# Graph network with edge-type weighted aggregation, attribute means and gated MLP

A Trainium2 kernel in raw Bass, and a series of changes to it. Each change is traced through the code, then its result is given.

With 12,500 nodes of 128 features, 400,000 edges of 96 attributes and a hidden width of 256, the kernel walks NS = 125 superblocks of 3,200 edges, each as 25 columns in NQ = 5 groups of Q = 5. The first loop sums edge attributes by source on the tensor engine and scatter-adds them into five DRAM tables, while it also looks up one weight per edge and writes normalised, projected node features to `feats_d`. In the second phase the scalar engine writes source indices into `idx_a`, gpsimd gathers feature rows into `gath`, the vector engine builds `onehot`, and the tensor engine sums into `bank[4]`, which is flushed into `acc`. Two superblocks behind (`LAG = 2`), `net` runs the node network for one tile of TN = 100 nodes, and the scalar engine's `between` hook writes the next superblock's indices inside it. Counted semaphores carry every order between engines and DMAs, and a flag in `general` selects a slower branch when the destinations do not fit the moving window.

## The inputs

The reference program's inputs, by name, type and shape:

~~~text
x: float32 [12500, 128]
src: int32 [400000]
dst: int32 [400000]
edge_attr_96: float32 [400000, 96]
edge_type_201: int32 [400000]
L0_gnn_weight: float32 [128, 128]
L0_gnn_alpha: float32 [201, 1]
L0_gnn_bias: float32 [128]
L1_gnn_u: float32 [16, 64]
L1_gnn_W1: float32 [224, 256]
L1_gnn_b1: float32 [256]
L1_gnn_W2: float32 [256, 256]
L1_gnn_b2: float32 [256]
L1_gnn_Wa: float32 [256, 1]
L1_gnn_ba: float32 [1]
L1_gnn_W3: float32 [384, 256]
L1_gnn_b3: float32 [256]
L1_gnn_W4: float32 [256, 128]
L1_gnn_b4: float32 [128]
~~~

## The kernel

This version passes the check below.

~~~python
import concourse.bass as bass
from concourse import mybir
from contextlib import ExitStack
def gnn_program(nc, x, src, dst, edge_attr_96, edge_type_201, L0_gnn_weight, L0_gnn_alpha, L0_gnn_bias,
                L1_gnn_W1, L1_gnn_b1, L1_gnn_W2, L1_gnn_b2, L1_gnn_Wa, L1_gnn_ba,
                L1_gnn_W3, L1_gnn_b3, L1_gnn_W4, L1_gnn_b4, out):
    fp32, bf16, i32 = mybir.dt.float32, mybir.dt.bfloat16, mybir.dt.int32
    ALU, ACT, AX = mybir.AluOpType, mybir.ActivationFunctionType, mybir.AxisListType
    ds = bass.ds
    N, D = x.shape
    E, FE = edge_attr_96.shape
    R1 = L0_gnn_alpha.shape[0]
    HID = L1_gnn_W1.shape[1]
    T = (E - N) // 2
    P = 128
    J = 25
    Q = 5
    SB = P * J
    NS = E // SB
    NQ = J // Q
    TN = N // NS
    FC = FE + 1
    NT = 99 * P
    W = 128
    WG = 512
    NWG = 25
    AC = NWG * WG
    LAG = 2
    assert NS * SB == E and NS * TN == N and NT >= N + P and AC >= N + W and Q * NQ == J
    MH = HID // P
    EPS = 1e-5
    ctx = ExitStack()
    with ctx:
        def sb(name, shape, dt=fp32):
            return ctx.enter_context(nc.sbuf_tensor(name, shape, dt))
        def sem(name):
            return ctx.enter_context(nc.semaphore(name))
        tables = [nc.dram_tensor(f"attr_sums_{k}", (NT, FC), fp32) for k in range(Q)]
        feats_d = nc.dram_tensor("feats_d", (N, D), fp32)
        vswap_d = nc.dram_tensor("vswap_d", (E,), fp32)
        ident = sb("ident", [P, P])
        identb = sb("identb", [P, P], bf16)
        later = sb("later", [P, P])
        iota_f = sb("iota_f", [P, WG])
        spare_row = sb("spare_row", [P, 1])
        alpha_row = sb("alpha_row", [P, R1])
        w0 = sb("w0", [D, D])
        bias0 = sb("bias0", [D, 1])
        w1x = sb("w1x", [P, HID])
        w1a = sb("w1a", [FE, HID])
        w2 = sb("w2", [P, MH, HID])
        wa = sb("wa", [P, MH])
        wab = sb("wab", [P, MH, P])
        w3 = sb("w3", [P, 1 + MH, HID])
        w4 = sb("w4", [P, MH, D])
        b1 = sb("b1", [P, MH])
        b2 = sb("b2", [P, MH])
        b3 = sb("b3", [P, MH])
        b4 = sb("b4", [P, 1])
        ba = sb("ba", [P, 1])
        src_all = sb("src_all", [P, (NS + 1) * J], i32)
        dst_then_v = sb("dst_then_v", [P, NS * J], i32)
        type_then_vswap = sb("type_then_vswap", [P, NS * J], i32)
        dst_all, v_all = dst_then_v[:, :], dst_then_v[:, :].bitcast(fp32)
        type_all, vswap_all = type_then_vswap[:, :], type_then_vswap[:, :].bitcast(fp32)
        dstrel_all = sb("dstrel_all", [P, NS * J])
        base_i = sb("base_i", [P, NS], i32)
        tile_end = sb("tile_end", [P, NS])
        late = sb("late", [P, NS])
        over = sb("over", [P, 4])
        worst = sb("worst", [P, 1])
        worst1 = sb("worst1", [1, 1])
        general = sb("general", [1, 1], i32)
        acc = sb("acc", [P, AC])
        attr = sb("attr", [P, J, FC])
        stage = sb("stage", [P, J, FC])
        same = sb("same", [P, Q, P])
        later_n = sb("later_n", [P, J])
        src_i2 = sb("src_i2", [P, 2, J], i32)
        src_hl = sb("src_hl", [P, 2, J], bf16)
        src_f = sb("src_f", [P, J])
        src_off = sb("src_off", [P, J])
        pick = sb("pick", [P, J])
        idx_b = sb("idx_b", [P, J], i32)
        type_f = sb("type_f", [P, J])
        v_t = sb("v_t", [P, J])
        junk = sb("junk", [P, Q, R1], bf16)
        x_t = sb("x_t", [TN, D])
        bn6 = sb("bn6", [TN, 6])
        mv = sb("mv", [TN, 2])
        var_eps = sb("var_eps", [TN, 1])
        std = sb("std", [TN, 1])
        rstd = sb("rstd", [TN, 1])
        nbias = sb("nbias", [TN, 1])
        h_t = sb("h_t", [TN, D])
        hT = sb("hT", [D, TN])
        f_t = sb("f_t", [TN, D])
        gath = sb("gath", [P, J, D])
        onehot = sb("onehot", [P, Q, WG])
        idx_a = sb("idx_a", [P, J], i32)
        rel_t = sb("rel_t", [P, J])
        alp_t = sb("alp_t", [P, J])
        tab_t = sb("tab_t", [TN, Q, FC])
        acc_t = sb("acc_t", [P, TN])
        x1_t = sb("x1_t", [TN, D])
        asum = sb("asum", [TN, FC])
        cnt1 = sb("cnt1", [TN, 1])
        rcnt = sb("rcnt", [TN, 1])
        agg_t = sb("agg_t", [TN, FE])
        aT = sb("aT", [FE, TN])
        z1 = sb("z1", [P, MH, TN])
        z2 = sb("z2", [P, MH, TN])
        att = sb("att", [P, TN])
        h2 = sb("h2", [P, MH, TN])
        z3 = sb("z3", [P, MH, TN])
        yT = sb("yT", [P, TN])
        y_t = sb("y_t", [TN, D])
        bank = [ctx.enter_context(nc.psum_tensor(f"bank{k}", [P, 512], fp32)) for k in range(8)]
        PART_END = {0: 3, 3: Q}
        def ring5(b, k, n):
            return bank[b][:, k * P:k * P + n] if k < 3 else bank[b + 1][:, (k - 3) * P:(k - 3) * P + n]
        s_edges = sem("s_edges")
        s_wts = sem("s_wts")
        s_zero = sem("s_zero")
        s_const = sem("s_const")
        s_prep = sem("s_prep")
        s_dstrel = sem("s_dstrel")
        s_over = sem("s_over")
        s_worst = sem("s_worst")
        s_general = sem("s_general")
        s_attr = [sem(f"s_attr{q}") for q in range(NQ)]
        s_meta = sem("s_meta")
        s_metaf = sem("s_metaf")
        s_row = sem("s_row")
        s_same = sem("s_same")
        s_sum = sem("s_sum")
        s_stage = sem("s_stage")
        s_pick = sem("s_pick")
        s_idx = sem("s_idx")
        s_tab = [sem(f"s_tab{k}") for k in range(Q)]
        s_type = sem("s_type")
        s_look = sem("s_look")
        s_v = sem("s_v")
        s_vst = sem("s_vst")
        s_x = sem("s_x")
        s_bn = sem("s_bn")
        s_std = sem("s_std")
        s_norm = sem("s_norm")
        s_h = sem("s_h")
        s_hp = sem("s_hp")
        s_hT = sem("s_hT")
        s_fp = sem("s_fp")
        s_f = sem("s_f")
        s_fst = sem("s_fst")
        s_ffree = sem("s_ffree")
        s_vsw = sem("s_vsw")
        s_idxa = sem("s_idxa")
        s_gath = [sem(f"s_gath{j}") for j in range(J)]
        s_alp = sem("s_alp")
        s_oh = sem("s_oh")
        s_mm = sem("s_mm")
        s_flush = sem("s_flush")
        g_oh = sem("g_oh")
        g_mm = sem("g_mm")
        g_rel = sem("g_rel")
        g_flush = sem("g_flush")
        s_tload = sem("s_tload")
        s_acct = sem("s_acct")
        s_accp = sem("s_accp")
        s_x1 = sem("s_x1")
        s_nrm2 = sem("s_nrm2")
        s_std2 = sem("s_std2")
        s_h1 = sem("s_h1")
        s_agg = sem("s_agg")
        s_tp = sem("s_tp")
        s_tT = sem("s_tT")
        s_z1p = sem("s_z1p")
        s_z1 = sem("s_z1")
        s_z2p = sem("s_z2p")
        s_z2 = sem("s_z2")
        s_lp = sem("s_lp")
        s_att = sem("s_att")
        s_h2 = sem("s_h2")
        s_z3p = sem("s_z3p")
        s_z3 = sem("s_z3")
        s_yp = sem("s_yp")
        s_yT = sem("s_yT")
        s_yt = sem("s_yt")
        s_y = sem("s_y")
        s_out = sem("s_out")
        s_yfree = sem("s_yfree")
        N_EDGES = 64
        block = ctx.enter_context(nc.Block())
        @block.sync
        def _(sp):
            v = lambda a: a.rearrange("(s p j) -> p s j", p=P, j=J)
            all3 = lambda t: t.rearrange("p (s j) -> p s j", j=J)
            sp.dma_start(all3(src_all[:, 0:NS * J]), v(src)).then_inc(s_edges, 16)
            sp.dma_start(all3(type_all), v(edge_type_201)).then_inc(s_edges, 16)
            sp.dma_start(all3(dst_all), v(dst)).then_inc(s_edges, 16)
            with nc.allow_non_contiguous_dma(reason="one index per superblock"):
                sp.dma_start(base_i[:, :], bass.AP(dst.tensor, 0, [[0, P], [SB, NS], [1, 1]])).then_inc(s_edges, 16)
            attr_v = edge_attr_96.rearrange("(s p j) f -> s p j f", p=P, j=J)
            x_v = x.rearrange("(t n) f -> t n f", n=TN)
            feats_v = feats_d.rearrange("(t n) f -> t n f", n=TN)
            def loads_b(s, first=False):
                for q in range(NQ):
                    if not first:
                        sp.wait_ge(s_sum, J + J * (s - 1) + Q * (q + 1))
                    sp.dma_start(attr[:, q * Q:(q + 1) * Q, 0:FE], attr_v[ds(s, 1), :, q * Q:(q + 1) * Q, :].rearrange(
                        "o p j f -> (o p) j f")).then_inc(s_attr[q], 16)
                    if q == 0:
                        sp.wait_ge(s_h, 1 + s)
                        sp.dma_start(x_t[:, :], x_v[ds(s, 1), :, :].rearrange("o n f -> (o n) f")).then_inc(s_x, 16)
            def store_f(s):
                sp.wait_ge(s_f, s + 2)
                sp.dma_start(feats_v[ds(s, 1), :, :].rearrange("o n f -> (o n) f"), f_t[:, :]).then_inc(s_fst, 16)
                sp.wait_ge(s_fst, 16 * (s + 1))
                sp.sem_inc(s_ffree, 1)
            def store_v(s, p0, p1, shift):
                sp.wait_ge(s_v, s + 1)
                dest = vswap_d[ds(s * SB + p0 * J + shift, (p1 - p0) * J)].rearrange("(p j) -> p j", j=J)
                sp.dma_start(dest, v_all[p0:p1, ds(s * J, J)]).then_inc(s_vst, 16)
            sp.sem_inc(s_ffree, 1)
            sp.wait_ge(s_h, 1)
            loads_b(0, first=True)
            cut1, cut2 = T // SB, 2 * T // SB
            pc1, pc2 = (T - cut1 * SB) // J, (2 * T - cut2 * SB) // J
            assert cut1 * SB + pc1 * J == T and cut2 * SB + pc2 * J == 2 * T
            spans = [(0, cut1, [(0, P, T)]), (cut1, cut1 + 1, [(0, pc1, T), (pc1, P, -T)]),
                     (cut1 + 1, cut2, [(0, P, -T)]), (cut2, cut2 + 1, [(0, pc2, -T), (pc2, P, 0)]),
                     (cut2 + 1, NS, [(0, P, 0)])]
            n_vst = 0
            for lo, hi, parts in spans:
                n_vst += (hi - lo) * len(parts)
                with sp.Fori(lo, hi if hi < NS else NS - 1) as s:
                    loads_b(s + 1)
                    store_f(s)
                    for p0, p1, shift in parts:
                        store_v(s, p0, p1, shift)
            store_f(NS - 1)
            store_v(NS - 1, 0, P, 0)
            sp.wait_ge(s_vst, 16 * n_vst)
            sp.dma_start(all3(vswap_all), v(vswap_d)).then_inc(s_vsw, 16)
            for k in range(Q):
                sp.wait_ge(s_tab[k], 16 * NQ + 16 * NS * NQ)
            sp.sem_inc(s_yfree, 1)
            with sp.Fori(0, NS) as t:
                sp.wait_ge(s_y, t + 1)
                sp.dma_start(x_t[:, :], x_v[ds(t, 1), :, :].rearrange("o n f -> (o n) f")).then_inc(s_tload, 16)
                for k in range(Q):
                    sp.dma_start(tab_t[:, k, :], tables[k][ds(t * TN, TN), :]).then_inc(s_tload, 16)
                sp.wait_ge(s_y, t + 2)
                sp.dma_start(out[ds(t * TN, TN), :], y_t[:, :]).then_inc(s_out, 16)
                sp.wait_ge(s_out, 16 * (t + 1))
                sp.sem_inc(s_yfree, 1)
            sp.wait_ge(s_out, 16 * NS)
        @block.gpsimd
        def _(gp):
            gp.memset(ident[:, :], 0.0).then_inc(s_const, 1)
            gp.memset(later[:, :], 1.0).then_inc(s_const, 1)
            gp.wait_ge(s_const, 2)
            gp.affine_select(out=ident[:, :], in_=ident[:, :], compare_op=ALU.not_equal, fill=1.0, base=0,
                             pattern=[[-1, P]], channel_multiplier=1).then_inc(s_const, 1)
            gp.affine_select(out=later[:, :], in_=later[:, :], compare_op=ALU.is_ge, fill=0.0, base=0,
                             pattern=[[1, P]], channel_multiplier=-1).then_inc(s_const, 1)
            gp.iota(iota_f[:, :], pattern=[[1, WG]], base=0, channel_multiplier=0,
                    allow_small_or_imprecise_dtypes=True).then_inc(s_const, 1)
            gp.iota(spare_row[:, :], pattern=[[0, 1]], base=N, channel_multiplier=1,
                    allow_small_or_imprecise_dtypes=True).then_inc(s_const, 1)
            gp.iota(tile_end[:, :], pattern=[[TN, NS]], base=TN * (1 - LAG), channel_multiplier=0,
                    allow_small_or_imprecise_dtypes=True).then_inc(s_const, 1)
            gp.wait_ge(s_zero, 1)
            rows = NT // P
            for n in range(NQ):
                a0, a1 = n * rows // NQ, (n + 1) * rows // NQ
                for k in range(Q):
                    if n:
                        gp.wait_ge(s_tab[k], 16 * n)
                    gp.dma_start(tables[k].rearrange("(p a) f -> p (a f)", p=P)[:, a0 * FC:a1 * FC],
                                 acc[:, 0:(a1 - a0) * FC]).then_inc(s_tab[k], 16)
            with gp.Fori(0, NS) as s:
                for q in range(NQ):
                    gp.wait_ge(s_idx, NQ * s + q + 1)
                    gp.nop(nofuse=True)
                    for k in range(Q):
                        j = q * Q + k
                        gp.wait_ge(s_tab[k], 16 * NQ + 16 * (NQ * s + q))
                        gp.nop(nofuse=True)
                        gp.indirect_dma_start(tables[k][:, :], bass.IndirectOffsetOnAxis(ap=idx_b[:, j:j + 1], axis=0),
                                              stage[:, j, :], None, compute_op=ALU.add).then_inc(s_tab[k], 16)
            gp.wait_ge(s_fst, 16 * NS)
            gp.nop(nofuse=True)
            with gp.Fori(0, NS) as s:
                for q in range(NQ):
                    gp.wait_ge(s_idxa, NQ * s + q + 1)
                    gp.nop(nofuse=True)
                    for k in range(Q):
                        j = q * Q + k
                        gp.indirect_dma_start(gath[:, j, :], None, feats_d[:, :],
                                              bass.IndirectOffsetOnAxis(ap=idx_a[:, j:j + 1], axis=0)
                                              ).then_inc(s_gath[j], 16)
        @block.tensor
        def _(pe):
            pe.sem_inc(s_sum, J)
            pe.sem_inc(s_mm, J)
            pe.wait_ge(s_prep, 1)
            pe.wait_ge(s_wts, 16 * N_WTS)
            pe.wait_ge(s_over, 6)
            nc.tensor.matmul(bank[7][0:1, 0:P], worst[:, :], ident[:, :], start=True, stop=True).then_inc(s_worst, 1)
            def rows(s, q):
                for k in range(Q):
                    j = q * Q + k
                    if j == 0:
                        pe.wait_ge(s_meta, s + 1)
                    if k in PART_END:
                        pe.wait_ge(s_same, J * s + q * Q + PART_END[k])
                    for half in range(2):
                        last = nc.tensor.matmul(ring5(0, k, P), src_hl[:, half, j:j + 1].to_broadcast([P, P]),
                                                identb[:, :], start=half == 0, stop=half == 1)
                    last.then_inc(s_row, 1)
            rows(0, 0)
            with pe.Fori(0, NS) as s:
                for q in range(NQ):
                    pe.wait_ge(s_attr[q], 16 * (s + 1))
                    for k in range(Q):
                        j = q * Q + k
                        pe.wait_ge(s_same, Q + J * s + j + 1)
                        if k in PART_END:
                            pe.wait_ge(s_stage, J * s + q * Q + PART_END[k])
                        ps = ring5(2, k, FC)
                        nc.tensor.matmul(ps, same[:, k, :], attr[:, j, :], start=True, stop=True).then_inc(s_sum, 1)
                    if q < NQ - 1:
                        rows(s, q + 1)
                    else:
                        rows(s + 1, 0)
                    if q == 2:
                        pe.wait_ge(s_h, s + 2)
                        nc.tensor.transpose(bank[5][:, 0:TN], h_t[:, :], ident[0:TN, 0:TN]).then_inc(s_hp, 1)
                    if q == 3:
                        pe.wait_ge(s_hT, s + 1)
                        pe.wait_ge(s_f, s + 1)
                        nc.tensor.matmul(bank[6][0:TN, 0:D], hT[:, :], w0[:, :], start=True, stop=True
                                         ).then_inc(s_fp, 1)
            def sums(s, q):
                for k in range(Q):
                    j = q * Q + k
                    if j == 0:
                        pe.wait_ge(s_flush, s + 1)
                    pe.wait_ge(s_gath[j], 16 * (s + 1))
                    pe.wait_ge(s_oh, J * s + j + 1)
                    nc.tensor.matmul(bank[4][:, 0:W], gath[:, j, :], onehot[:, k, 0:W],
                                     start=j == 0, stop=j == J - 1).then_inc(s_mm, 1)
            def net(t, part):
                if part == 0:
                    pe.wait_ge(s_acct, t + 1)
                    nc.tensor.transpose(bank[0][0:TN, 0:D], acc_t[:, :], ident[:, :]).then_inc(s_accp, 1)
                if part == 1:
                    pe.wait_ge(s_h1, t + 1)
                    nc.tensor.transpose(bank[0][:, 128:128 + TN], h_t[:, :], ident[0:TN, 0:TN])
                    pe.wait_ge(s_agg, 4 * (t + 1))
                    nc.tensor.transpose(bank[0][0:FE, 256:256 + TN], agg_t[:, :], ident[0:TN, 0:TN]).then_inc(s_tp, 1)
                    pe.wait_ge(s_tT, 2 * (t + 1))
                    for m in range(MH):
                        col = slice(m * P, (m + 1) * P)
                        nc.tensor.matmul(bank[1][:, m * P:m * P + TN], w1x[:, col], hT[:, :], start=True, stop=False)
                        last = nc.tensor.matmul(bank[1][:, m * P:m * P + TN], w1a[:, col], aT[:, :],
                                                start=False, stop=True)
                    last.then_inc(s_z1p, 1)
                if part == 2:
                    pe.wait_ge(s_z1, MH * (t + 1))
                    for m in range(MH):
                        for c in range(MH):
                            last = nc.tensor.matmul(bank[2][:, m * P:m * P + TN], w2[:, c, m * P:(m + 1) * P],
                                                    z1[:, c, :], start=c == 0, stop=c == MH - 1)
                    last.then_inc(s_z2p, 1)
                    pe.wait_ge(s_z2, MH * (t + 1))
                    for c in range(MH):
                        last = nc.tensor.matmul(bank[3][:, 0:TN], wab[:, c, :], z2[:, c, :],
                                                start=c == 0, stop=c == MH - 1)
                    last.then_inc(s_lp, 1)
                if part == 3:
                    pe.wait_ge(s_h2, t + 1)
                    for m in range(MH):
                        for c in range(1 + MH):
                            last = nc.tensor.matmul(bank[5][:, m * P:m * P + TN], w3[:, c, m * P:(m + 1) * P],
                                                    hT[:, :] if c == 0 else h2[:, c - 1, :],
                                                    start=c == 0, stop=c == MH)
                    last.then_inc(s_z3p, 1)
                    pe.wait_ge(s_z3, MH * (t + 1))
                    for c in range(MH):
                        last = nc.tensor.matmul(bank[6][:, 0:TN], w4[:, c, :], z3[:, c, :],
                                                start=c == 0, stop=c == MH - 1)
                    last.then_inc(s_yp, 1)
                if part == 4:
                    pe.wait_ge(s_yT, t + 1)
                    nc.tensor.transpose(bank[7][0:TN, 0:D], yT[:, :], ident[:, :]).then_inc(s_yt, 1)
            def superblock(s, with_net):
                for q in range(NQ):
                    sums(s, q)
                    if with_net:
                        net(s - LAG, q)
            def sums_general(s, w):
                n = s * NWG + w
                pe.wait_ge(g_flush, n + 1)
                for q in range(NQ):
                    pe.wait_ge(g_oh, n * NQ + q + 1)
                    for k in range(Q):
                        j = q * Q + k
                        last = nc.tensor.matmul(bank[4][:, 0:WG], gath[:, j, :], onehot[:, k, :],
                                                start=j == 0, stop=j == J - 1)
                    last.then_inc(g_mm, 1)
            pe.wait_ge(s_general, 1)
            flag = pe.value_load(general[0:1, 0:1], min_val=0, max_val=1)
            with pe.If(flag):
                with pe.Fori(0, NS) as s:
                    for j in range(J):
                        pe.wait_ge(s_gath[j], 16 * (s + 1))
                    pe.nop(nofuse=True)
                    with pe.Fori(0, NWG) as w:
                        sums_general(s, w)
                with pe.Fori(0, NS) as t:
                    for part in range(5):
                        net(t, part)
            with pe.Else():
                with pe.Fori(0, LAG) as s:
                    superblock(s, False)
                with pe.Fori(LAG, NS) as s:
                    superblock(s, True)
                with pe.Fori(NS - LAG, NS) as t:
                    for part in range(5):
                        net(t, part)
        @block.scalar
        def _(act):
            act.sem_inc(s_h, 1)
            act.sem_inc(s_f, 1)
            act.sem_inc(s_stage, Q)
            with nc.allow_non_contiguous_dma(reason="small parameter columns"):
                act.dma_start(alpha_row[:, :], bass.AP(L0_gnn_alpha.tensor, 0, [[0, P], [1, R1]])).then_inc(s_wts, 16)
                act.dma_start(w0[:, :], L0_gnn_weight).then_inc(s_wts, 16)
                act.dma_start(bias0[:, :], L0_gnn_bias.rearrange("(p o) -> p o", o=1)).then_inc(s_wts, 16)
                act.dma_start(w1x[:, :], L1_gnn_W1[0:D, :]).then_inc(s_wts, 16)
                act.dma_start(w1a[:, :], L1_gnn_W1[D:D + FE, :]).then_inc(s_wts, 16)
                act.dma_start(w2[:, :, :], L1_gnn_W2.rearrange("(c p) n -> p c n", p=P)).then_inc(s_wts, 16)
                act.dma_start(w3[:, :, :], L1_gnn_W3.rearrange("(c p) n -> p c n", p=P)).then_inc(s_wts, 16)
                act.dma_start(w4[:, :, :], L1_gnn_W4.rearrange("(c p) n -> p c n", p=P)).then_inc(s_wts, 16)
                act.dma_start(wa[:, :], L1_gnn_Wa.rearrange("(c p) o -> p (c o)", p=P)).then_inc(s_wts, 16)
                act.dma_start(b1[:, :], L1_gnn_b1.rearrange("(c p) -> p c", p=P)).then_inc(s_wts, 16)
                act.dma_start(b2[:, :], L1_gnn_b2.rearrange("(c p) -> p c", p=P)).then_inc(s_wts, 16)
                act.dma_start(b3[:, :], L1_gnn_b3.rearrange("(c p) -> p c", p=P)).then_inc(s_wts, 16)
                act.dma_start(b4[:, :], L1_gnn_b4.rearrange("(p o) -> p o", o=1)).then_inc(s_wts, 16)
                act.dma_start(ba[:, :], bass.AP(L1_gnn_ba.tensor, 0, [[0, P], [1, 1]])).then_inc(s_wts, 16)
            act.wait_ge(s_wts, 16 * N_WTS)
            with act.Fori(0, NS) as s:
                for q in range(NQ):
                    for k in range(Q):
                        j = q * Q + k
                        if k in PART_END:
                            act.wait_ge(s_sum, J + J * s + q * Q + PART_END[k])
                        act.wait_ge(s_tab[k], 16 * (NQ * s + q + 1))
                        nc.scalar.activation(stage[:, j, :], ring5(2, k, FC), ACT.Copy).then_inc(s_stage, 1)
                    if q == 0:
                        act.wait_ge(s_bn, 4 * s + 3)
                        nc.scalar.activation(std[:, :], var_eps[:, :], ACT.Sqrt).then_inc(s_std, 1)
                    if q == 1:
                        act.wait_ge(s_norm, s + 1)
                        nc.scalar.activation(h_t[:, :], x_t[:, :], ACT.Relu, bias=nbias[:, :], scale=rstd[:, :]
                                             ).then_inc(s_h, 1)
                    if q == 2:
                        act.wait_ge(s_hp, s + 1)
                        nc.scalar.activation(hT[:, :], bank[5][:, 0:TN], ACT.Copy).then_inc(s_hT, 1)
                    if q == 4:
                        act.wait_ge(s_fp, s + 1)
                        act.wait_ge(s_ffree, s + 1)
                        nc.scalar.activation(f_t[:, :], bank[6][0:TN, 0:D], ACT.Copy).then_inc(s_f, 1)
            def indices(s, q):
                act.wait_ge(s_mm, J * s + Q * (q + 1))
                nc.scalar.activation(idx_a[:, q * Q:(q + 1) * Q], src_all[:, ds(s * J + q * Q, Q)], ACT.Copy
                                     ).then_inc(s_idxa, 1)
            def net(t, between=lambda q: None):
                act.wait_ge(s_nrm2, 5 * t + 3)
                nc.scalar.activation(std[:, :], var_eps[:, :], ACT.Sqrt).then_inc(s_std2, 1)
                act.wait_ge(s_nrm2, 5 * (t + 1))
                nc.scalar.activation(h_t[:, :], x1_t[:, :], ACT.Relu, bias=nbias[:, :], scale=rstd[:, :]
                                     ).then_inc(s_h1, 1)
                act.wait_ge(s_tp, t + 1)
                nc.scalar.activation(hT[:, :], bank[0][:, 128:128 + TN], ACT.Copy).then_inc(s_tT, 1)
                nc.scalar.activation(aT[:, :], bank[0][0:FE, 256:256 + TN], ACT.Copy).then_inc(s_tT, 1)
                act.wait_ge(s_z1p, t + 1)
                for m in range(MH):
                    nc.scalar.activation(z1[:, m, :], bank[1][:, m * P:m * P + TN], ACT.Relu, bias=b1[:, m:m + 1]
                                         ).then_inc(s_z1, 1)
                between(0)
                act.wait_ge(s_z2p, t + 1)
                for m in range(MH):
                    nc.scalar.activation(z2[:, m, :], bank[2][:, m * P:m * P + TN], ACT.Identity, bias=b2[:, m:m + 1]
                                         ).then_inc(s_z2, 1)
                act.wait_ge(s_lp, t + 1)
                nc.scalar.activation(att[:, :], bank[3][:, 0:TN], ACT.Sigmoid, bias=ba[:, :]).then_inc(s_att, 1)
                between(1)
                act.wait_ge(s_z3p, t + 1)
                for m in range(MH):
                    nc.scalar.activation(z3[:, m, :], bank[5][:, m * P:m * P + TN], ACT.Relu, bias=b3[:, m:m + 1]
                                         ).then_inc(s_z3, 1)
                act.wait_ge(s_yp, t + 1)
                nc.scalar.activation(yT[:, :], bank[6][:, 0:TN], ACT.Identity, bias=b4[:, :]).then_inc(s_yT, 1)
                between(2)
                between(3)
                between(4)
            for q in range(NQ):
                indices(0, q)
            act.wait_ge(s_general, 1)
            flag = act.value_load(general[0:1, 0:1], min_val=0, max_val=1)
            with act.If(flag):
                with act.Fori(1, NS) as s:
                    for q in range(NQ):
                        indices(s, q)
                with act.Fori(0, NS) as t:
                    net(t)
            with act.Else():
                with act.Fori(0, LAG) as s:
                    for q in range(NQ):
                        indices(s + 1, q)
                with act.Fori(LAG, NS) as s:
                    net(s - LAG, lambda q: indices(s + 1, q))
                with act.Fori(NS - LAG, NS) as t:
                    net(t)
        @block.vector
        def _(dve):
            dve.sem_inc(s_same, Q)
            dve.sem_inc(s_look, 1)
            dve.sem_inc(s_flush, 1)
            nc.vector.memset(acc[:, :], 0.0).then_inc(s_zero, 1)
            nc.vector.memset(attr[:, :, FE:FC], 1.0)
            nc.vector.memset(src_all[:, NS * J:(NS + 1) * J], 0)
            dve.wait_ge(s_wts, 16 * N_WTS)
            nc.vector.memset(alpha_row[:, 0:1], 0.0)
            for c in range(MH):
                nc.vector.tensor_copy(wab[:, c, :], wa[:, c:c + 1].to_broadcast([P, P]))
            dve.wait_ge(s_const, 7)
            nc.vector.tensor_copy(identb[:, :], ident[:, :]).then_inc(s_prep, 1)
            dve.wait_ge(s_edges, N_EDGES)
            nc.vector.tensor_tensor(dstrel_all[:, :].rearrange("p (s j) -> p s j", j=J),
                                    dst_all.rearrange("p (s j) -> p s j", j=J),
                                    base_i[:, :].unsqueeze(2).to_broadcast([P, NS, J]), ALU.subtract
                                    ).then_inc(s_dstrel, 1)
            dve.wait_ge(s_dstrel, 1)
            nc.vector.tensor_reduce(over[:, 0:1], dstrel_all[:, :], AX.X, ALU.max).then_inc(s_over, 1)
            nc.vector.tensor_reduce(over[:, 1:2], dstrel_all[:, :], AX.X, ALU.min, negate=True).then_inc(s_over, 1)
            nc.vector.tensor_tensor(late[:, :], tile_end[:, :], base_i[:, :], ALU.subtract).then_inc(s_over, 1)
            dve.wait_ge(s_over, 3)
            nc.vector.tensor_reduce(over[:, 2:3], late[:, :], AX.X, ALU.max).then_inc(s_over, 1)
            nc.vector.tensor_scalar(over[:, 3:4], over[:, 0:1], float(1 - W), None, ALU.add).then_inc(s_over, 1)
            dve.wait_ge(s_over, 5)
            nc.vector.tensor_reduce(worst[:, :], over[:, 1:4], AX.X, ALU.max).then_inc(s_over, 1)
            dve.wait_ge(s_worst, 1)
            nc.vector.tensor_reduce(worst1[:, :], bank[7][0:1, 0:P], AX.X, ALU.max).then_inc(s_over, 1)
            dve.wait_ge(s_over, 7)
            nc.vector.tensor_scalar(general[:, :], worst1[:, :], 0.0, None, ALU.is_gt).then_inc(s_general, 1)
            def convert_src(s, first=False):
                nc.vector.tensor_scalar(src_i2[:, 0, :], src_all[:, ds(s * J, J)], 0x7F80, None, ALU.bitwise_and
                                        ).then_inc(s_metaf, 1)
                nc.vector.tensor_scalar(src_i2[:, 1, :], src_all[:, ds(s * J, J)], 0x7F, None, ALU.bitwise_and
                                        ).then_inc(s_metaf, 1)
                if not first:
                    dve.wait_ge(s_same, Q + J * s)
                    dve.nop(nofuse=True)
                nc.vector.tensor_copy(src_f[:, :], src_all[:, ds(s * J, J)]).then_inc(s_metaf, 1)
                dve.wait_ge(s_metaf, 3 * s + 3)
                nc.vector.tensor_copy(src_hl[:, :, :], src_i2[:, :, :]).then_inc(s_meta, 1)
            convert_src(0, first=True)
            with dve.Fori(0, NS) as s:
                nc.vector.tensor_copy(type_f[:, :], type_all[:, ds(s * J, J)]).then_inc(s_type, 1)
                nc.vector.tensor_scalar(src_off[:, :], src_f[:, :], spare_row[:, 0:1], None, ALU.subtract
                                        ).then_inc(s_pick, 1)
                for q in range(NQ):
                    group = slice(q * Q, (q + 1) * Q)
                    for k in range(Q):
                        j = q * Q + k
                        if k in PART_END:
                            dve.wait_ge(s_row, J * s + q * Q + PART_END[k])
                        dve.wait_ge(s_sum, J - Q + J * s + j + 1)
                        nc.vector.scalar_tensor_tensor(same[:, k, :], ring5(0, k, P), src_f[:, j:j + 1],
                                                       later[:, :], ALU.is_equal, ALU.mult,
                                                       accum_out=later_n[:, j:j + 1]).then_inc(s_same, 1)
                    if q == NQ - 1:
                        convert_src(s + 1)
                    for k in range(Q):
                        j = q * Q + k
                        if j == 0:
                            dve.wait_ge(s_type, s + 1)
                        if k == 0:
                            dve.wait_ge(s_look, NQ * s + q + 1)
                        last = nc.vector.scalar_tensor_tensor(junk[:, k, :], iota_f[:, 0:R1], type_f[:, j:j + 1],
                                                              alpha_row[:, :], ALU.is_equal, ALU.mult,
                                                              accum_out=v_t[:, j:j + 1])
                    last.then_inc(s_look, 1)
                    dve.wait_ge(s_same, Q + J * s + Q * (q + 1))
                    dve.wait_ge(s_pick, (NQ + 1) * s + q + 1)
                    nc.vector.scalar_tensor_tensor(pick[:, group], later_n[:, group], 1.0, src_off[:, group],
                                                   ALU.is_equal, ALU.mult).then_inc(s_pick, 1)
                    dve.wait_ge(s_pick, (NQ + 1) * s + q + 2)
                    dve.wait_ge(s_stage, Q + J * s + Q * (q + 1))
                    nc.vector.tensor_scalar(idx_b[:, group], pick[:, group], spare_row[:, 0:1], None, ALU.add
                                            ).then_inc(s_idx, 1)
                    if q == 0:
                        dve.wait_ge(s_x, 16 * (s + 1))
                        nc.vector.bn_stats(bn6[:, :], x_t[:, :]).then_inc(s_bn, 1)
                        dve.wait_ge(s_bn, 4 * s + 1)
                        dve.nop(nofuse=True)
                        nc.vector.bn_aggr(mv[:, :], bn6[:, :]).then_inc(s_bn, 1)
                        dve.wait_ge(s_bn, 4 * s + 2)
                        nc.vector.tensor_scalar(var_eps[:, :], mv[:, 1:2], EPS, None, ALU.add).then_inc(s_bn, 1)
                    if q == 1:
                        dve.wait_ge(s_std, s + 1)
                        nc.vector.reciprocal(rstd[:, :], std[:, :]).then_inc(s_bn, 1)
                        dve.wait_ge(s_bn, 4 * s + 4)
                        nc.vector.scalar_tensor_tensor(nbias[:, :], mv[:, 0:1], -1.0, rstd[:, :], ALU.mult, ALU.mult
                                                       ).then_inc(s_norm, 1)
                dve.wait_ge(s_look, NQ * (s + 1) + 1)
                nc.vector.tensor_copy(v_all[:, ds(s * J, J)], v_t[:, :]).then_inc(s_v, 1)
            dve.sem_inc(s_y, 1)
            dve.wait_ge(s_vsw, 16)
            def onehots(s, q):
                if q == 0:
                    nc.vector.tensor_copy(rel_t[:, :], dstrel_all[:, ds(s * J, J)]).then_inc(s_alp, 1)
                    nc.vector.tensor_tensor(alp_t[:, :], v_all[:, ds(s * J, J)], vswap_all[:, ds(s * J, J)], ALU.add
                                            ).then_inc(s_alp, 1)
                    dve.wait_ge(s_alp, 2 * (s + 1))
                for k in range(Q):
                    j = q * Q + k
                    dve.wait_ge(s_mm, J - Q + J * s + j + 1)
                    nc.vector.tensor_scalar(onehot[:, k, 0:W], iota_f[:, 0:W], rel_t[:, j:j + 1], alp_t[:, j:j + 1],
                                            ALU.is_equal, ALU.mult).then_inc(s_oh, 1)
            def flush(s):
                dve.wait_ge(s_mm, J + J * (s + 1))
                base = dve.value_load(base_i[0:1, ds(s, 1)], min_val=0, max_val=N - 1)
                nc.vector.tensor_tensor(acc[:, ds(base, W)], acc[:, ds(base, W)], bank[4][:, 0:W], ALU.add
                                        ).then_inc(s_flush, 1)
            def net(t, part, flushes, count):
                if part == 0:
                    dve.wait_ge(flushes, count + 1)
                    nc.vector.tensor_scalar(acc_t[:, :], acc[:, ds(t * TN, TN)], bias0[:, 0:1], None, ALU.add
                                            ).then_inc(s_acct, 1)
                    dve.wait_ge(s_tload, 16 * (Q + 1) * (t + 1))
                    nc.vector.tensor_reduce(asum[:, :], tab_t[:, :, :].rearrange("p k f -> p f k"), AX.X, ALU.add
                                            ).then_inc(s_agg, 1)
                    dve.wait_ge(s_agg, 4 * t + 1)
                    nc.vector.tensor_scalar(cnt1[:, :], asum[:, FE:FC], 1.0, None, ALU.max).then_inc(s_agg, 1)
                    dve.wait_ge(s_agg, 4 * t + 2)
                    nc.vector.reciprocal(rcnt[:, :], cnt1[:, :]).then_inc(s_agg, 1)
                    dve.wait_ge(s_agg, 4 * t + 3)
                    nc.vector.tensor_scalar(agg_t[:, :], asum[:, 0:FE], rcnt[:, 0:1], None, ALU.mult
                                            ).then_inc(s_agg, 1)
                if part == 1:
                    dve.wait_ge(s_accp, t + 1)
                    nc.vector.tensor_tensor(x1_t[:, :], bank[0][0:TN, 0:D], x_t[:, :], ALU.add).then_inc(s_x1, 1)
                    dve.wait_ge(s_x1, t + 1)
                    nc.vector.bn_stats(bn6[:, :], x1_t[:, :]).then_inc(s_nrm2, 1)
                    dve.wait_ge(s_nrm2, 5 * t + 1)
                    dve.nop(nofuse=True)
                    nc.vector.bn_aggr(mv[:, :], bn6[:, :]).then_inc(s_nrm2, 1)
                    dve.wait_ge(s_nrm2, 5 * t + 2)
                    nc.vector.tensor_scalar(var_eps[:, :], mv[:, 1:2], EPS, None, ALU.add).then_inc(s_nrm2, 1)
                if part == 2:
                    dve.wait_ge(s_std2, t + 1)
                    nc.vector.reciprocal(rstd[:, :], std[:, :]).then_inc(s_nrm2, 1)
                    dve.wait_ge(s_nrm2, 5 * t + 4)
                    nc.vector.scalar_tensor_tensor(nbias[:, :], mv[:, 0:1], -1.0, rstd[:, :], ALU.mult, ALU.mult
                                                   ).then_inc(s_nrm2, 1)
                if part == 3:
                    dve.wait_ge(s_att, t + 1)
                    nc.vector.tensor_tensor(h2[:, :, :], z2[:, :, :],
                                            att[:, :].unsqueeze(1).to_broadcast([P, MH, TN]), ALU.mult
                                            ).then_inc(s_h2, 1)
                if part == 4:
                    dve.wait_ge(s_yt, t + 1)
                    dve.wait_ge(s_yfree, t + 1)
                    nc.vector.tensor_tensor(y_t[:, :], bank[7][0:TN, 0:D], x1_t[:, :], ALU.add).then_inc(s_y, 1)
            def superblock(s, with_net):
                for q in range(NQ):
                    onehots(s, q)
                    if q == NQ - 1:
                        flush(s)
                    if with_net:
                        net(s - LAG, q, s_flush, s)
            def window_general(s, w):
                n = s * NWG + w
                for q in range(NQ):
                    dve.wait_ge(g_mm, n * NQ + q + 1)
                    for k in range(Q):
                        j = q * Q + k
                        last = nc.vector.tensor_scalar(onehot[:, k, :], iota_f[:, :], rel_t[:, j:j + 1],
                                                       alp_t[:, j:j + 1], ALU.is_equal, ALU.mult)
                    last.then_inc(g_oh, 1)
                dve.wait_ge(g_mm, (n + 1) * NQ + 1)
                nc.vector.tensor_scalar(rel_t[:, :], rel_t[:, :], float(-WG), None, ALU.add).then_inc(g_rel, 1)
                dve.wait_ge(g_rel, (NWG + 3) * s + w + 4)
                nc.vector.tensor_tensor(acc[:, ds(w * WG, WG)], acc[:, ds(w * WG, WG)], bank[4][:, 0:WG], ALU.add
                                        ).then_inc(g_flush, 1)
            dve.wait_ge(s_general, 1)
            flag = dve.value_load(general[0:1, 0:1], min_val=0, max_val=1)
            with dve.If(flag):
                dve.sem_inc(g_flush, 1)
                dve.sem_inc(g_mm, 1)
                with dve.Fori(0, NS) as s:
                    nc.vector.tensor_copy(rel_t[:, :], dstrel_all[:, ds(s * J, J)]).then_inc(g_rel, 1)
                    nc.vector.tensor_tensor(alp_t[:, :], v_all[:, ds(s * J, J)], vswap_all[:, ds(s * J, J)], ALU.add
                                            ).then_inc(g_rel, 1)
                    dve.wait_ge(g_rel, (NWG + 3) * s + 2)
                    nc.vector.tensor_tensor(rel_t[:, :], rel_t[:, :], base_i[:, ds(s, 1)].to_broadcast([P, J]), ALU.add
                                            ).then_inc(g_rel, 1)
                    dve.wait_ge(g_rel, (NWG + 3) * s + 3)
                    dve.nop(nofuse=True)
                    with dve.Fori(0, NWG) as w:
                        window_general(s, w)
                    dve.sem_inc(s_mm, J)
                with dve.Fori(0, NS) as t:
                    for part in range(5):
                        net(t, part, g_flush, NS * NWG)
            with dve.Else():
                with dve.Fori(0, LAG) as s:
                    superblock(s, False)
                with dve.Fori(LAG, NS) as s:
                    superblock(s, True)
                with dve.Fori(NS - LAG, NS) as t:
                    for part in range(5):
                        net(t, part, s_flush, NS)
N_WTS = 14
_INS = ['x', 'src', 'dst', 'edge_attr_96', 'edge_type_201', 'L0_gnn_weight', 'L0_gnn_alpha', 'L0_gnn_bias',
        'L1_gnn_W1', 'L1_gnn_b1', 'L1_gnn_W2', 'L1_gnn_b2', 'L1_gnn_Wa', 'L1_gnn_ba',
        'L1_gnn_W3', 'L1_gnn_b3', 'L1_gnn_W4', 'L1_gnn_b4']
def kernel(**inputs):
    import numpy as np
    import concourse.bacc as bacc
    from concourse.bass_utils import run_bass_kernel_spmd as run
    nc = bacc.Bacc("TRN2", target_bir_lowering=False, num_devices=1)
    arrays, args = {}, []
    for name in _INS:
        a = np.ascontiguousarray(inputs[name])
        arrays[f"in_{name}"] = a
        args.append(nc.dram_tensor(f"in_{name}", a.shape, mybir.dt.from_np(a.dtype), kind="ExternalInput").ap())
    out = nc.dram_tensor("out", inputs['x'].shape, mybir.dt.float32, kind="ExternalOutput").ap()
    gnn_program(nc, *args, out)
    r = run(nc, [arrays], core_ids=[0])
    return r.results[0]["out"]
~~~

## The check

Each version is built for the chip and then run in the instruction-level simulator with its race detector on. The run must end, and the outputs must be finite and agree with the reference within bounds. A version can fail by a data race (a PSUM bank conflict among them), a semaphore race, a deadlock, NaN or inf, wrong values, a read of memory that it has not written, or a refusal by the build. The simulator fills memory that was never written with NaN and refuses most reads of bytes that still belong to an earlier tile.

## Change 1, to the kernel above

~~~diff
--- before.py
+++ after.py
@@ -28,6 +28,7 @@
     LAG = 2
     assert NS * SB == E and NS * TN == N and NT >= N + P and AC >= N + W and Q * NQ == J
     MH = HID // P
+    ZC = -(-NT // P // NQ) * FC
     EPS = 1e-5
     ctx = ExitStack()
     with ctx:
@@ -59,9 +60,9 @@
         b4 = sb("b4", [P, 1])
         ba = sb("ba", [P, 1])
         src_all = sb("src_all", [P, (NS + 1) * J], i32)
-        dst_then_v = sb("dst_then_v", [P, NS * J], i32)
+        dst_all = sb("dst_all", [P, NS * J], i32)
+        v_all = sb("v_all", [P, NS * J])
         type_then_vswap = sb("type_then_vswap", [P, NS * J], i32)
-        dst_all, v_all = dst_then_v[:, :], dst_then_v[:, :].bitcast(fp32)
         type_all, vswap_all = type_then_vswap[:, :], type_then_vswap[:, :].bitcast(fp32)
         dstrel_all = sb("dstrel_all", [P, NS * J])
         base_i = sb("base_i", [P, NS], i32)
~~~

The change gives `dst_all` and `v_all` separate SBUF tensors in place of two views of `dst_then_v`, and defines a constant `ZC`. Two things are to be checked: whether every use of `dst_all` and `v_all`, including `all3(dst_all)` and the `ds` slices, is valid on a tensor rather than a view, and whether the extra `[P, NS * J]` tensor fits in SBUF beside `acc` and the rest.

`all3` calls `t.rearrange(...)`, and the kernel already calls that method on unsliced handles at `tables[k].rearrange(...)` and `feats_d.rearrange(...)`. The slices `v_all[p0:p1, ds(s * J, J)]` and `v_all[:, ds(s * J, J)]` have the form of `src_all[:, ds(s * J, J)]`, which is also a tensor. `dst_all` is i32 and `v_all` takes the fp32 default of `sb`, the dtypes of the old views. `dst_all` is read only for `dstrel_all`. The first vector loop writes all 125 column groups of `v_all`; `store_v` reads each after `s_v`, and `onehots` reads after `s_vsw`, whose DMA follows `16 * n_vst`. Every use is valid and reads written data.

Per partition, `acc` takes 51,200 bytes, the five edge columns 12,600 + 4 × 12,500 = 62,600, `attr` and `stage` 19,400, `gath` 12,800 and `onehot` 10,240. The remaining tensors add about 32,000, so the sum is about 188,100. The Trainium skill's page "SBUF — State Buffer" gives about 208 KiB usable, or 212,992 bytes. The extra 12,500 bytes fit.

Verdict: it passes the check.

Result: the version passed the check.

## Change 2, to the kernel above

~~~diff
--- before.py
+++ after.py
@@ -28,6 +28,7 @@
     LAG = 2
     assert NS * SB == E and NS * TN == N and NT >= N + P and AC >= N + W and Q * NQ == J
     MH = HID // P
+    ZC = -(-NT // P // NQ) * FC
     EPS = 1e-5
     ctx = ExitStack()
     with ctx:
@@ -245,15 +246,21 @@
             for k in range(Q):
                 sp.wait_ge(s_tab[k], 16 * NQ + 16 * NS * NQ)
             sp.sem_inc(s_yfree, 1)
-            with sp.Fori(0, NS) as t:
-                sp.wait_ge(s_y, t + 1)
+            def load_a(t):
                 sp.dma_start(x_t[:, :], x_v[ds(t, 1), :, :].rearrange("o n f -> (o n) f")).then_inc(s_tload, 16)
                 for k in range(Q):
                     sp.dma_start(tab_t[:, k, :], tables[k][ds(t * TN, TN), :]).then_inc(s_tload, 16)
-                sp.wait_ge(s_y, t + 2)
+            def store_y(t):
+                sp.wait_ge(s_y, t + 1)
                 sp.dma_start(out[ds(t * TN, TN), :], y_t[:, :]).then_inc(s_out, 16)
                 sp.wait_ge(s_out, 16 * (t + 1))
                 sp.sem_inc(s_yfree, 1)
+            load_a(0)
+            with sp.Fori(0, NS - 1) as t:
+                sp.wait_ge(s_x1, t + 1)
+                load_a(t + 1)
+                store_y(t)
+            store_y(NS - 1)
             sp.wait_ge(s_out, 16 * NS)
         @block.gpsimd
         def _(gp):
@@ -268,6 +275,7 @@
                     allow_small_or_imprecise_dtypes=True).then_inc(s_const, 1)
             gp.iota(spare_row[:, :], pattern=[[0, 1]], base=N, channel_multiplier=1,
                     allow_small_or_imprecise_dtypes=True).then_inc(s_const, 1)
+            gp.memset(acc[:, ZC:AC], 0.0).then_inc(s_zero, 1)
             gp.iota(tile_end[:, :], pattern=[[TN, NS]], base=TN * (1 - LAG), channel_multiplier=0,
                     allow_small_or_imprecise_dtypes=True).then_inc(s_const, 1)
             gp.wait_ge(s_zero, 1)
@@ -478,6 +486,7 @@
                 nc.scalar.activation(idx_a[:, q * Q:(q + 1) * Q], src_all[:, ds(s * J + q * Q, Q)], ACT.Copy
                                      ).then_inc(s_idxa, 1)
             def net(t, between=lambda q: None):
+                between(0)
                 act.wait_ge(s_nrm2, 5 * t + 3)
                 nc.scalar.activation(std[:, :], var_eps[:, :], ACT.Sqrt).then_inc(s_std2, 1)
                 act.wait_ge(s_nrm2, 5 * (t + 1))
@@ -486,26 +495,25 @@
                 act.wait_ge(s_tp, t + 1)
                 nc.scalar.activation(hT[:, :], bank[0][:, 128:128 + TN], ACT.Copy).then_inc(s_tT, 1)
                 nc.scalar.activation(aT[:, :], bank[0][0:FE, 256:256 + TN], ACT.Copy).then_inc(s_tT, 1)
+                between(1)
                 act.wait_ge(s_z1p, t + 1)
                 for m in range(MH):
                     nc.scalar.activation(z1[:, m, :], bank[1][:, m * P:m * P + TN], ACT.Relu, bias=b1[:, m:m + 1]
                                          ).then_inc(s_z1, 1)
-                between(0)
+                between(2)
                 act.wait_ge(s_z2p, t + 1)
                 for m in range(MH):
                     nc.scalar.activation(z2[:, m, :], bank[2][:, m * P:m * P + TN], ACT.Identity, bias=b2[:, m:m + 1]
                                          ).then_inc(s_z2, 1)
                 act.wait_ge(s_lp, t + 1)
                 nc.scalar.activation(att[:, :], bank[3][:, 0:TN], ACT.Sigmoid, bias=ba[:, :]).then_inc(s_att, 1)
-                between(1)
+                between(3)
                 act.wait_ge(s_z3p, t + 1)
                 for m in range(MH):
                     nc.scalar.activation(z3[:, m, :], bank[5][:, m * P:m * P + TN], ACT.Relu, bias=b3[:, m:m + 1]
                                          ).then_inc(s_z3, 1)
                 act.wait_ge(s_yp, t + 1)
                 nc.scalar.activation(yT[:, :], bank[6][:, 0:TN], ACT.Identity, bias=b4[:, :]).then_inc(s_yT, 1)
-                between(2)
-                between(3)
                 between(4)
             for q in range(NQ):
                 indices(0, q)
@@ -530,7 +538,7 @@
             dve.sem_inc(s_same, Q)
             dve.sem_inc(s_look, 1)
             dve.sem_inc(s_flush, 1)
-            nc.vector.memset(acc[:, :], 0.0).then_inc(s_zero, 1)
+            nc.vector.memset(acc[:, 0:ZC], 0.0).then_inc(s_zero, 1)
             nc.vector.memset(attr[:, :, FE:FC], 1.0)
             nc.vector.memset(src_all[:, NS * J:(NS + 1) * J], 0)
             dve.wait_ge(s_wts, 16 * N_WTS)
@@ -619,7 +627,7 @@
                                                        ).then_inc(s_norm, 1)
                 dve.wait_ge(s_look, NQ * (s + 1) + 1)
                 nc.vector.tensor_copy(v_all[:, ds(s * J, J)], v_t[:, :]).then_inc(s_v, 1)
-            dve.sem_inc(s_y, 1)
+            dve.wait_ge(s_zero, 2)
             dve.wait_ge(s_vsw, 16)
             def onehots(s, q):
                 if q == 0:
~~~

The change prefetches tiles through `load_a` and `store_y`, splits the zeroing of `acc` between two engines, and respaces the `between` calls. Two things are to be checked: whether `gp.wait_ge(s_zero, 1)` guarantees that `acc[:, 0:ZC]` is zeroed before the table-clearing DMAs read it, and whether `s_x1` at `t + 1` guarantees that `x_t` and `tab_t` are no longer needed when `load_a(t + 1)` overwrites them.

`s_zero` now receives one increment from `nc.vector.memset(acc[:, 0:ZC], 0.0)` and one from `gp.memset(acc[:, ZC:AC], 0.0)`. The table-clearing DMAs read `acc[:, 0:(a1 - a0) * FC]`. The 99 rows are cut in five, so `a1 - a0` is at most 20 and `ZC` is `20 * FC`: the DMAs read only the vector engine's part. Pool's own memset stands before `gp.wait_ge(s_zero, 1)`, and Pool's only earlier wait is on `s_const`, which Pool itself raises. A count of 1 therefore says that one memset has ended, not which. If Pool's ends first, the DMAs copy columns that the vector engine has yet to zero, on a chip too.

`s_x1` is raised by the add that reads `x_t`. The reduce that reads `tab_t` is earlier, and `dve.wait_ge(s_agg, 4 * t + 1)` stands between them, so `s_x1` at `t + 1` frees both buffers. `dve.wait_ge(s_zero, 2)` needs both memsets and is exact. Only the wait for 1 is ambiguous: two engines can satisfy it.

Verdict: it fails with a semaphore race.

Result: the version failed with a semaphore race.

~~~text
SemaphoreRace: Pool (I-437) waits for semaphore $102 s_zero >= 1, which can be met by DVE (I-1925) (incremented it to 1) and also by Pool (I-434) (incremented it to 2): on hardware the wait may pass after either.
~~~

## Change 3, to the kernel above

~~~diff
--- before.py
+++ after.py
@@ -486,11 +486,12 @@
                 act.wait_ge(s_tp, t + 1)
                 nc.scalar.activation(hT[:, :], bank[0][:, 128:128 + TN], ACT.Copy).then_inc(s_tT, 1)
                 nc.scalar.activation(aT[:, :], bank[0][0:FE, 256:256 + TN], ACT.Copy).then_inc(s_tT, 1)
+                between(1)
                 act.wait_ge(s_z1p, t + 1)
                 for m in range(MH):
                     nc.scalar.activation(z1[:, m, :], bank[1][:, m * P:m * P + TN], ACT.Relu, bias=b1[:, m:m + 1]
                                          ).then_inc(s_z1, 1)
-                between(0)
+                between(2)
                 act.wait_ge(s_z2p, t + 1)
                 for m in range(MH):
                     nc.scalar.activation(z2[:, m, :], bank[2][:, m * P:m * P + TN], ACT.Identity, bias=b2[:, m:m + 1]
~~~

The change inserts `between(1)` before the `s_z1p` wait in the scalar engine's `net` and replaces the following `between(0)` with `between(2)`. Two things are to be checked: whether the calls in `net` write all `NQ` column groups of `idx_a` for the next superblock, and whether each `s_idxa` value awaited before a gather implies that its own group has been written.

The scalar engine's `net` now calls `between` with 1, 2, 1, 2, 3, 4. Group 0 is absent, so from superblock 3 on `idx_a[:, 0:5]` keeps superblock 2's sources, and there are six increments where the gathers count five.

`s_idxa` is 15 when the first `net` starts, at s = 2. `indices(3, 1)` makes it 16, which releases group 0's gathers on old indices. `indices(3, 2)` makes it 17, which releases group 1's gathers, and these read `idx_a[:, 5:10]`. After `att`, the second `between(1)` writes those columns again. Its wait is `s_mm` at 25 × 3 + 10 = 85. `s_mm` began at J, so this proves 60 matmuls, through `sums(2, 1)`, which needed `s_gath[5]` at 16 × 3 = 48. Superblock 3's gather of column 5 ends at 64, and that wait does not cover it.

The write can thus land while the gather still reads `idx_a`: a write-after-read race in the first `net`. The stale group 0 would also give wrong features, but that shows only when the outputs are compared.

Verdict: it fails with a data race.

Result: the version failed with a data race.

~~~text
RaceCondition: Single-core race (core 0)
WRITE(idx_a) without proper synchronization with prior op READ(idx_a) that updates s_gath5 to 64, but this WRITE only waited on s_gath5 >= 48.
Prior Instruction I-679 :  PL DMACopy out=[dt.float32@gath_set+640:[[3200, 128], [1, 128]]] in=[dt.float32@feats_d_set:[[128, 12500], [1, 128]], dt.int32@idx_a_set+5:[[25, 128], [1, 1]], R[Pool_last_index_677]] queue=qPoolDynamic mode=Copy oob_is_err=True cce_op=AluOpType.bypass single_packet=False ant_dge_precooked=False  update:S[s_gath5]+=16
Current Instruction I-1845 : ACT Activation wait:S[s_mm]>=R[Activation_tmp_1818] out=[dt.int32@idx_a_set+5:[[25, 128], [1, 5]]] in=[dt.int32@src_all_set:R[Activation_tmp_1825][[3150, 128], [1, 5]], 0, 1, 0] func=ActivationFunctionType.Copy  update:S[s_idxa]++1
~~~

## Change 4, to the kernel above

~~~diff
--- before.py
+++ after.py
@@ -28,6 +28,7 @@
     LAG = 2
     assert NS * SB == E and NS * TN == N and NT >= N + P and AC >= N + W and Q * NQ == J
     MH = HID // P
+    ZC = -(-NT // P // NQ) * FC
     EPS = 1e-5
     ctx = ExitStack()
     with ctx:
@@ -245,8 +246,7 @@
             for k in range(Q):
                 sp.wait_ge(s_tab[k], 16 * NQ + 16 * NS * NQ)
             sp.sem_inc(s_yfree, 1)
-            with sp.Fori(0, NS) as t:
-                sp.wait_ge(s_y, t + 1)
+            def load_a(t):
                 sp.dma_start(x_t[:, :], x_v[ds(t, 1), :, :].rearrange("o n f -> (o n) f")).then_inc(s_tload, 16)
                 for k in range(Q):
                     sp.dma_start(tab_t[:, k, :], tables[k][ds(t * TN, TN), :]).then_inc(s_tload, 16)
@@ -268,6 +268,7 @@
                     allow_small_or_imprecise_dtypes=True).then_inc(s_const, 1)
             gp.iota(spare_row[:, :], pattern=[[0, 1]], base=N, channel_multiplier=1,
                     allow_small_or_imprecise_dtypes=True).then_inc(s_const, 1)
+            gp.memset(acc[:, ZC:AC], 0.0).then_inc(s_zero, 1)
             gp.iota(tile_end[:, :], pattern=[[TN, NS]], base=TN * (1 - LAG), channel_multiplier=0,
                     allow_small_or_imprecise_dtypes=True).then_inc(s_const, 1)
             gp.wait_ge(s_zero, 1)
@@ -478,6 +479,7 @@
                 nc.scalar.activation(idx_a[:, q * Q:(q + 1) * Q], src_all[:, ds(s * J + q * Q, Q)], ACT.Copy
                                      ).then_inc(s_idxa, 1)
             def net(t, between=lambda q: None):
+                between(0)
                 act.wait_ge(s_nrm2, 5 * t + 3)
                 nc.scalar.activation(std[:, :], var_eps[:, :], ACT.Sqrt).then_inc(s_std2, 1)
                 act.wait_ge(s_nrm2, 5 * (t + 1))
@@ -486,11 +488,12 @@
                 act.wait_ge(s_tp, t + 1)
                 nc.scalar.activation(hT[:, :], bank[0][:, 128:128 + TN], ACT.Copy).then_inc(s_tT, 1)
                 nc.scalar.activation(aT[:, :], bank[0][0:FE, 256:256 + TN], ACT.Copy).then_inc(s_tT, 1)
+                between(1)
                 act.wait_ge(s_z1p, t + 1)
                 for m in range(MH):
                     nc.scalar.activation(z1[:, m, :], bank[1][:, m * P:m * P + TN], ACT.Relu, bias=b1[:, m:m + 1]
                                          ).then_inc(s_z1, 1)
-                between(0)
+                between(2)
                 act.wait_ge(s_z2p, t + 1)
                 for m in range(MH):
                     nc.scalar.activation(z2[:, m, :], bank[2][:, m * P:m * P + TN], ACT.Identity, bias=b2[:, m:m + 1]
@@ -504,8 +507,6 @@
                                          ).then_inc(s_z3, 1)
                 act.wait_ge(s_yp, t + 1)
                 nc.scalar.activation(yT[:, :], bank[6][:, 0:TN], ACT.Identity, bias=b4[:, :]).then_inc(s_yT, 1)
-                between(2)
-                between(3)
                 between(4)
             for q in range(NQ):
                 indices(0, q)
@@ -530,7 +531,7 @@
             dve.sem_inc(s_same, Q)
             dve.sem_inc(s_look, 1)
             dve.sem_inc(s_flush, 1)
-            nc.vector.memset(acc[:, :], 0.0).then_inc(s_zero, 1)
+            nc.vector.memset(acc[:, 0:ZC], 0.0).then_inc(s_zero, 1)
             nc.vector.memset(attr[:, :, FE:FC], 1.0)
             nc.vector.memset(src_all[:, NS * J:(NS + 1) * J], 0)
             dve.wait_ge(s_wts, 16 * N_WTS)
@@ -619,7 +620,7 @@
                                                        ).then_inc(s_norm, 1)
                 dve.wait_ge(s_look, NQ * (s + 1) + 1)
                 nc.vector.tensor_copy(v_all[:, ds(s * J, J)], v_t[:, :]).then_inc(s_v, 1)
-            dve.sem_inc(s_y, 1)
+            dve.wait_ge(s_zero, 2)
             dve.wait_ge(s_vsw, 16)
             def onehots(s, q):
                 if q == 0:
~~~

The change replaces the output loop's header with `def load_a(t)`, splits the zeroing of `acc`, replaces the `s_y` increment with an `s_zero` wait, and rearranges the `between` calls. Two things are to be checked: whether the tile loads and output stores are issued often enough for `s_tload` and `s_out` to reach their awaited values, and whether `between` covers each `idx_a` group once per superblock.

The loads, the store and its waits are now the body of `load_a`, a name that appears only in its own definition. `s_tload` stays at 0 against 16 × 6 = 96, and `s_out` at 0 against `16 * NS`. In `net` the `between` calls are 0, 1, 2, 1, 4: five increments, but group 3 is skipped and group 1 written twice. Both faults belong to the second phase, after the first loop over the superblocks.

Pool meets an earlier one before any superblock. `nc.vector.memset(acc[:, 0:ZC], 0.0)` and `gp.memset(acc[:, ZC:AC], 0.0)` each add 1 to `s_zero`, and `gp.wait_ge(s_zero, 1)` follows Pool's own memset. Pool's previous wait is on `s_const`, raised by Pool itself, so either memset can satisfy the count of 1. The DMAs behind the wait read `acc[:, 0:(a1 - a0) * FC]`, at most `20 * FC` columns, which is exactly `ZC` and wholly the vector engine's share. If Pool's memset ends first, unzeroed columns go into `tables`. The wait for `s_zero` is a semaphore race, on a chip as well.

Verdict: it fails with a semaphore race.

Result: the version failed with a semaphore race.

~~~text
SemaphoreRace: Pool (I-389) waits for semaphore $102 s_zero >= 1, which can be met by DVE (I-1873) (incremented it to 1) and also by Pool (I-386) (incremented it to 2): on hardware the wait may pass after either.
~~~

## Change 5, to the kernel above

~~~diff
--- before.py
+++ after.py
@@ -504,8 +504,6 @@
                                          ).then_inc(s_z3, 1)
                 act.wait_ge(s_yp, t + 1)
                 nc.scalar.activation(yT[:, :], bank[6][:, 0:TN], ACT.Identity, bias=b4[:, :]).then_inc(s_yT, 1)
-                between(2)
-                between(3)
                 between(4)
             for q in range(NQ):
                 indices(0, q)
~~~

The change removes the `between(2)` and `between(3)` calls near the end of the scalar engine's `net`. Two things are to be checked: whether `s_idxa` still reaches `NQ * s + q + 1` for every gather group that waits on it, and whether every column group of `idx_a` holds the next superblock's sources when `indirect_dma_start` reads it.

`s_idxa` is 15 before the first `net`, five from `indices(0, q)` and ten from the `LAG` loop. The calls left are `between(0)`, `between(1)` and `between(4)`, so each superblock adds 3 where the gathers use 5: the count is 18 after s = 2 and 21 after s = 3. Superblock 4's group 0 needs 21 and passes; group 1 needs 22, which is `indices(5, 0)`, placed after `z1` in the scalar engine's `net(2)`.

That `net` waits for `s_nrm2` at 15. The vector engine has raised it to 13 in part 1, and the last two increments are in part 2, behind `onehots(4, 2)`. Its column 10 waits for `s_mm` at 20 + 100 + 11 = 131, the matmul of column 5 in superblock 4. The tensor engine holds that matmul for `s_gath[5]` at 80, and Pool issues that gather only once `s_idxa` is 22. The circle is closed.

Groups 2 and 3 also keep superblock 2's sources, so superblock 3 already gathers wrong rows, but values are compared only at the end.

Verdict: it deadlocks.

Result: the version deadlocked.

~~~text
DeadlockException: Deadlock detected!
simulate(): machine quiescent with 11 timeline(s) still parked — deadlock:
  Core 0: PE waits for PL, PL waits for ACT, ACT waits for DVE, DVE waits for PE.
  The program has branches, so an instruction said to be still to come may never run.
  Core 0: PE is stuck at I-1310 (RegisterAlu, just before kernel.py:352): s_gath5 (Sem149) is 64 and must be >= 80. PL I-679 (DMACopy, kernel.py:300) adds 16 on each pass of its loop, and PL is stuck in that loop at I-676.
  Core 0: PL is stuck at I-676 (EventSemaphore, just before kernel.py:300): s_idxa (Sem143) is 21 and must be >= 22. ACT I-1828 (Activation, kernel.py:478) adds 1 on each pass of its loop, and ACT is stuck in that loop at I-1810; 2 more instructions would add to it.
[cut]
~~~
